# A change to a kernel

A Trainium2 kernel in raw Bass. Each change is traced through the code before it is run; then its result is given, and at the end why.

## The inputs

From the reference program:

~~~python
kernel_name = 'mk_seq_postln_d1_jaxref_r8_c7cab3'
_drawn_inputs = setup_inputs
def setup_inputs(seed: int=0):
    np.random.seed(seed)
    _w = jnp.asarray
    def _L0_attn_setup():
        import jax, jax.numpy as jnp
        import numpy as np
        B, S, D = (2, 256, 512)
        NH, NKV = (32, 8)
        HD = D // NH
        N_REP = NH // NKV
        key = jax.random.key(seed)
        ks = jax.random.split(key, 5)
        scale = 0.02
        return {'x': jax.random.normal(ks[0], (B, S, D), dtype=jnp.float32), 'wq': jax.random.normal(ks[1], (D, NH * HD), dtype=jnp.float32) * scale, 'wk': jax.random.normal(ks[2], (D, NKV * HD), dtype=jnp.float32) * scale, 'wv': jax.random.normal(ks[3], (D, NKV * HD), dtype=jnp.float32) * scale, 'wo': jax.random.normal(ks[4], (NH * HD, D), dtype=jnp.float32) * scale}
    _L0_attn_in = _L0_attn_setup()
    def _L0_ffn_setup():
        import jax, jax.numpy as jnp
        import numpy as np
        DIM = 512
        INTER = 1792
        SPARSITY = 32
        RANK = 16
        key = jax.random.key(seed)
        ks = jax.random.split(key, 5)
        B, T = (32, 1)
        x = jax.random.normal(ks[0], (B, T, DIM), dtype=jnp.float32)
        c1_w = jax.random.normal(ks[1], (RANK, DIM), dtype=jnp.float32) * (1.0 / np.sqrt(DIM))
        c2_w = jax.random.normal(ks[2], (INTER, RANK), dtype=jnp.float32) * (1.0 / np.sqrt(RANK))
        w1 = jax.random.normal(ks[3], (INTER, DIM), dtype=jnp.float32) * (1.0 / np.sqrt(DIM))
        w2t = jax.random.normal(ks[4], (INTER, DIM), dtype=jnp.float32) * (1.0 / np.sqrt(INTER))
        return {'x': x, 'c1_w': c1_w, 'c2_w': c2_w, 'w1': w1, 'w2t': w2t}
    _L0_ffn_in = _L0_ffn_setup()
    _d = {'L0_attn_x': _L0_attn_in['x'], 'L0_attn_wq': _L0_attn_in['wq'], 'L0_attn_wk': _L0_attn_in['wk'], 'L0_attn_wv': _L0_attn_in['wv'], 'L0_attn_wo': _L0_attn_in['wo'], 'L0_ffn_c1_w': _L0_ffn_in['c1_w'], 'L0_ffn_c2_w': _L0_ffn_in['c2_w'], 'L0_ffn_w1': _L0_ffn_in['w1'], 'L0_ffn_w2t': _L0_ffn_in['w2t']}
    _x0 = _d['L0_attn_x']
    _d['L0_attn_x'] = jax.random.normal(jax.random.fold_in(jax.random.key(seed), 1), (4, 512, 512), dtype=_x0.dtype)
    del _x0
    return _d
def setup_inputs(seed=0):
    import zlib
    import numpy as np
    out = dict(_drawn_inputs(seed))
    spreads = {}
    factors = {'L0_attn_wq': 6.906, 'L0_attn_wk': 6.764, 'L0_attn_wv': 3.314, 'L0_attn_wo': 3.225}
    for name, (base, spread) in spreads.items():
        noise = np.random.default_rng([zlib.crc32(name.encode()), seed]).standard_normal(out[name].shape)
        drawn = base * np.exp(spread * noise) if base else spread * noise
        out[name] = jnp.asarray(drawn.astype(out[name].dtype))
    for name, factor in factors.items():
        out[name] = (out[name] * factor).astype(out[name].dtype)
    return out
~~~

## The kernel

This version passes the check below. Parts that the changes do not touch are left out, as marked.

~~~python
import concourse.bass as bass
from concourse import mybir
from contextlib import ExitStack
F32 = mybir.dt.float32
F32R = mybir.dt.float32r
BF16 = mybir.dt.bfloat16
ALU = mybir.AluOpType
ACT = mybir.ActivationFunctionType
AX = mybir.AxisListType
P = 128
NB = 4
S = 512
D = 512
NH, NKV = 32, 8
HD = D // NH
REP = NH // NKV
KT = D // P
TT = S // P
KV = NKV * HD
INTER, BLK, RANK = 1792, 32, 16
MT = INTER // P
CH = 448
NC = INTER // CH
EPS = 1e-5
DMA = 16
STACK = 3 * HD
SHIFT = STACK
ROWS = STACK + 2
VW = 2 * HD
VG = NKV // 2
Q_UNIT = 2 * 2 * HD * 2 * S
K_UNIT = STACK * S
V_HALF = P * TT * VG * VW
SUMS = P * S
NU = NB * NKV
def _scratch(nc, name, n):
    return nc.dram_tensor(name, (n,), F32, kind="Internal").ap()
def _projection_memory(nc):
    with ExitStack() as ctx:
        sb = lambda name, shape, dt=F32: ctx.enter_context(nc.sbuf_tensor(name, shape, dt))
        WQ = D + 2 * KV
# ... lines 42 to 50 left out
def _attend(nc, x, xT, w_qkv, wo, c1, c2, w1, dram, x1, projection, keep):
# ... lines 52 to 55 left out
    QR = 4
    TASKS = REP + 2
    LAST = NB * TASKS
    FIRST_MAXIMA = LAST - 11
    with ExitStack() as ctx:
        sb = lambda name, shape, dt=F32: ctx.enter_context(nc.sbuf_tensor(name, shape, dt))
        sem = lambda name: ctx.enter_context(nc.semaphore(name))
        sems = lambda name, n: [sem(f"{name}{j}") for j in range(n)]
        ps = lambda name, shape: ctx.enter_context(nc.psum_tensor(name, shape, F32))
# ... lines 65 to 72 left out
        k_ = [sb(f"k{j}", [P, S], F32R) for j in range(QR)]
# ... lines 74 to 79 left out
        ps_max = [ps(f"ps_max{j}", [P, 2, S]) for j in range(2)]
# ... lines 81 to 89 left out
        unit_in, v_in, shift_in = sems("unit_in", QR), sems("v_in", 2), sems("shift_in", QR)
        max_mm, max_red = sem("max_mm"), sem("max_red")
        max_high, max_split, max_turned, shift_ready = (sem("max_high"), sem("max_split"),
                                                        sem("max_turned"), sem("shift_ready"))
# ... lines 94 to 104 left out
        LOADS = 6
        WO_AT = ((5, 0), (5, 2), (6, 0), (6, 2))
        HIGH_AT = ((3, 2), (3, 3), (4, 0), (4, 1))
        block = ctx.enter_context(nc.Block())
        def parts_out(m, j):
            return sum(3 if i % (REP + 1) == REP else 2 for i in range(m) if i % 3 == j)
        def maxima_at(b, s):
            at = 2 * (TASKS * b + s - FIRST_MAXIMA)
            return [divmod(i, 8) for i in range(at, at + 2) if 0 <= i < 16]
        def projections_done(eng):
            eng.wait_ge(evacuated, LAST)
            for j in range(3):
                eng.wait_ge(part_out[j], DMA * parts_out(NB * (REP + 1), j))
            eng.wait_ge(v_out, 2 * DMA * NB)
            eng.wait_ge(pre, 6)
        @block.sync
        def _(sp):
            def load_x(b, k):
                if b >= 2:
                    sp.wait_ge(x_split, KT * (b - 1))
                sp.dma_start(x_raw[b % 2][:, k], xT[b, k * P:(k + 1) * P]).then_inc(xt_in[b % 2][k], DMA)
            def store_projection(b, s):
                sp.wait_ge(evacuated, TASKS * b + s + 1)
                if s == 0:
                    for f in range(2):
                        at = (2 * b + f) * V_HALF
                        sp.dma_start(vs[at:at + V_HALF].rearrange("(p k g c) -> p k g c", p=P, k=TT, g=VG),
                                     v_new[:, :, f * VG:(f + 1) * VG]).then_inc(v_out, DMA)
                    return
                s -= 1
                j = ((REP + 1) * b + s) % 3
                h, l = part_h[j][:].bitcast(F32), part_l[j][:].bitcast(F32)
                if s < REP:
                    dst = qs[b * NKV * Q_UNIT:(b + 1) * NKV * Q_UNIT].rearrange(
                        "(g a s d j t) -> a j s g d t", g=NKV, a=2, s=2, d=HD, j=2)[s % 2, s // 2]
                    parts = (h, l)
                else:
                    dst = ks[b * NKV * K_UNIT:(b + 1) * NKV * K_UNIT].rearrange(
                        "(g s d t) -> s g d t", g=NKV, s=3, d=HD)
# ... lines 144 to 146 left out
            def load_unit(n):
                j, b = n % QR, n // NKV
                if n >= QR:
                    sp.wait_ge(pv_done, TT * (n - QR + 1))
                elif n == 0:
                    sp.wait_ge(ones_set, 2 * QR + 1)
                if n % NKV == 0:
                    for i in range(3):
                        sp.wait_ge(part_out[i], DMA * parts_out((b + 1) * (REP + 1), i))
                for a in range(2):
                    at = n * Q_UNIT + a * 2 * HD * 2 * S
                    for lo, rows in ((0, 2 * HD), (2 * HD, HD)):
                        sp.dma_start(q[j][64 * a + lo:64 * a + lo + rows].bitcast(F32),
                                     qs[at:at + rows * 2 * S].rearrange("(s j t) -> s j t", s=rows, j=2)
                                     ).then_inc(unit_in[j], DMA)
                    sp.dma_start(k_[j][64 * a:64 * a + STACK].bitcast(F32),
                                 ks[n * K_UNIT:(n + 1) * K_UNIT].rearrange("(s t) -> s t", t=S)
                                 ).then_inc(unit_in[j], DMA)
            def load_v(f):
                if f >= 2:
                    sp.wait_ge(pv_done, TT * VG * (f - 1))
                sp.wait_ge(v_out, 2 * DMA * (f // 2 + 1))
                sp.dma_start(v[f % 2][:].rearrange("p k g c -> p (k g c)"),
                             vs[f * V_HALF:(f + 1) * V_HALF].rearrange("(p c) -> p c", p=P)).then_inc(v_in[f % 2], DMA)
            def send_shift(n):
                sp.wait_ge(shift_ready, n + 1)
                for a in range(2):
                    sp.dma_start(q[n % QR][64 * a + SHIFT:64 * a + SHIFT + 2].bitcast(F32),
                                 shift[n % 2][4 * a:4 * a + 4].bitcast(F32)
                                 ).then_inc(shift_in[n % QR], DMA)
            def store_unit(n):
                sp.wait_ge(stage_ready, n + 1)
                sp.dma_start(sums[n * SUMS:(n + 1) * SUMS].rearrange("(p t) -> p t", p=P), stage[n % 2][:]
                             ).then_inc(stage_out[n % 2], DMA)
            def load_sums(n):
                b, g = n // NKV, n % NKV
                if g == 0 and b:
                    sp.wait_ge(att_split, REP * b)
                sp.wait_ge(stage_out[n % 2], DMA * (n // 2 + 1))
                src = sums[n * SUMS:(n + 1) * SUMS].rearrange("(r h d t) -> h d r t", r=REP, h=2, d=HD)
                sp.dma_start(att[HD * g:HD * (g + 1)], src[0]).then_inc(sums_in, DMA)
                sp.dma_start(den[HD * g:HD * (g + 1)], src[1, 0].rearrange("r (n t) -> r n t", t=P)
                             ).then_inc(sums_in, DMA)
            def spread_reciprocals(b):
                at = b * NH * S
                sp.wait_ge(inverted, b + 1)
                sp.dma_start(rden[at:at + NH * S].rearrange("(p t) -> p t", p=P), inv_den[:]).then_inc(rden_out, DMA)
                sp.wait_ge(rden_out, DMA * (b + 1))
                sp.dma_start(inv[:].rearrange("p r t -> p (r t)"),
                             rden[at:at + NH * S].rearrange("(g o t) -> g o t", g=NKV, o=1).broadcast_to(
                                 [NKV, HD, REP * S])).then_inc(inv_in, DMA)
            def load_residual(b, t):
                i = b * TT + t
                if i >= 2:
                    sp.wait_ge(y_ready, i - 1)
                sp.dma_start(x_sb[i % 2][:], x[i * P * D:(i + 1) * P * D].rearrange("(p d) -> p d", p=P)
                             ).then_inc(x_in[i % 2], DMA)
            def store_x1(b):
                sp.wait_ge(x1_ready, TT * (b + 1))
                sp.dma_start(x1[b * S * D:(b + 1) * S * D].rearrange("(t p d) -> p t d", t=TT, p=P),
                             y[:]).then_inc(x1_out, DMA)
            def load_f(t):
                if t < 2:
                    sp.wait_ge(y_ready, TT * (NB - 1))
                    sp.wait_ge(x1_out, DMA)
                else:
                    sp.wait_ge(turned_mm, t - 1)
                sp.dma_start(x_sb[t % 2][:], x1[t * P * D:(t + 1) * P * D].rearrange("(p d) -> p d", p=P)
                             ).then_inc(f_in[t % 2], DMA)
# ... lines 216 to 218 left out
            for k in range(KT):
                load_x(1, k)
            for b in range(NB):
                if b + 2 < NB:
                    for k in range(KT):
                        load_x(b + 2, k)
                for s in range(TASKS):
                    store_projection(b, s)
                    if b == NB - 1 and s == 2:
                        send_shift(0)
                if b == NB - 3:
                    for n in range(3):
                        load_unit(n)
                    load_v(0)
                    load_v(1)
            projections_done(sp)
            for n in range(NU):
                b, g = n // NKV, n % NKV
                if n:
                    store_unit(n - 1)
                if n + 3 < NU:
                    load_unit(n + 3)
                if g % VG == 1 and 1 < n // VG + 1 < 2 * NB:
                    load_v(n // VG + 1)
                if n + 1 < NU:
                    send_shift(n + 1)
                for t in range(TT):
                    if b and WO_AT[t][0] == g + 1:
                        load_residual(b - 1, t)
                for i in {2: (), 3: (), 4: (n - 4, n - 3, n - 2)}.get(g, (n - 2,)):
                    if i >= 0:
                        load_sums(i)
                if b and g == 2:
                    spread_reciprocals(b - 1)
                if b > 1 and g == 0:
                    store_x1(b - 2)
            load_f(0)
            load_f(1)
            store_unit(NU - 1)
            load_f(2)
            load_f(3)
            load_sums(NU - 2)
            load_sums(NU - 1)
            spread_reciprocals(NB - 1)
            store_x1(NB - 2)
            sp.wait_ge(x1_out, (NB - 1) * DMA)
        @block.gpsimd
        def _(pool):
            nc.gpsimd.memset(neg_half[:], -0.5).then_inc(powers_set, 1)
            nc.gpsimd.memset(c1_raw[:], 0.0).then_inc(pre_zero, 1)
            nc.gpsimd.memset(c2_raw[:], 0.0).then_inc(pre_zero, 1)
            pool.dma_start(wo_raw[:], wo.rearrange("(r p) n -> p r n", p=P)).then_inc(pre_in, DMA)
            pool.wait_ge(pre_zero, 2)
            for n in range(3):
                pool.dma_start(c1_raw[:, :, 32 * n:32 * n + RANK],
                               c1.rearrange("(k p) n -> p k n", p=P)).then_inc(pre_in, DMA)
                pool.dma_start(c2_raw[32 * n:32 * n + RANK, :], c2).then_inc(pre_in, DMA)
            pool.wait_ge(pre_in, 7 * DMA)
            nc.gpsimd.tensor_copy(wo_h[:], wo_raw[:]).then_inc(pre, 1)
# ... lines 278 to 287 left out
            def load_w1(i):
                if i >= 2:
                    pool.wait_ge(w1_low, i - 1)
                pool.dma_start(w1_raw[i % 2][:], w1_v[:, i // NC, (i % NC) * CH:(i % NC + 1) * CH]
                               ).then_inc(w1_in[i % 2], DMA)
# ... lines 293 to 315 left out
        def _(act):
            def high_x(b, k):
                act.wait_ge(xt_in[b % 2][k], DMA * (b // 2 + 1))
                if b >= 2 and k == 0:
                    act.wait_ge(projected, TASKS * (b - 1))
                nc.scalar.activation(x_h[b % 2][:, k], x_raw[b % 2][:, k], ACT.Copy).then_inc(x_high, 1)
            def turn_shift(n):
                act.wait_ge(max_turned, n + 1)
                if n >= 2:
                    act.wait_ge(shift_in[(n - 2) % QR], 2 * DMA * ((n - 2) // QR + 1))
                nc.scalar.activation(shift[n % 2][:], ps_x[0:8], ACT.Copy).then_inc(shift_ready, 1)
            def take_sums(n):
                act.wait_ge(pv_done, TT * (n + 1))
                if n >= 2:
                    act.wait_ge(stage_out[n % 2], DMA * (n // 2))
                nc.scalar.activation(stage[n % 2][:], ps_pv[:], ACT.Copy).then_inc(stage_ready, 1)
            def high_att(b, r):
                act.wait_ge(att_scaled, REP * b + r + 1)
                if b and r == 0:
                    act.wait_ge(wo_done, TT * b)
                nc.scalar.activation(att_h[:, r], att[:, r], ACT.Copy).then_inc(att_high, 1)
# ... lines 337 to 342 left out
            for b in range(NB):
                for s in range(1, TASKS):
# ... lines 345 to 350 left out
                    if b == NB - 1 and s == 2:
                        turn_shift(0)
                if b + 2 < NB:
                    for k in range(KT):
                        high_x(b + 2, k)
            for n in range(NU):
                b, g = n // NKV, n % NKV
                for kt in range(TT):
                    for r in range(REP):
                        i = (n * TT + kt) * REP + r
                        act.wait_ge(st_mm, i + 1)
                        if r == 0 and n * TT + kt >= 2:
                            act.wait_ge(pv_done, n * TT + kt - 1)
                        nc.scalar.activation(probs[kt % 2][:, r], ps_st[r % 2][:], ACT.Exp,
                                             scale=float(HD) ** -0.5).then_inc(exp_done, 1)
                        if b and r == 2 and (g, kt) in HIGH_AT:
                            high_att(b - 1, HIGH_AT.index((g, kt)))
                    if kt == 0:
                        if n:
                            take_sums(n - 1)
                        if n + 1 < NU:
                            turn_shift(n + 1)
            take_sums(NU - 1)
            for r in range(REP):
                high_att(NB - 1, r)
        @block.vector
        def _(dve):
            def low_x(b, k):
                dve.wait_ge(x_high, KT * b + k + 1)
                nc.vector.tensor_tensor(x_l[b % 2][:, k], x_raw[b % 2][:, k], x_h[b % 2][:, k].bitcast(F32),
                                        ALU.subtract).then_inc(x_split, 1)
            def row_max(n, i):
                dve.wait_ge(max_mm, 8 * n + i + 1)
                if n and i == 0:
                    dve.wait_ge(max_split, n)
                nc.vector.tensor_reduce(neg_max[:, i // 2, :, i % 2], ps_max[i % 2][:], AX.X, ALU.max,
                                        negate=True).then_inc(max_red, 1)
            def split_max(n):
                dve.wait_ge(max_red, 8 * (n + 1))
                if n:
                    dve.wait_ge(max_turned, n)
                nc.vector.tensor_copy(max_parts[:, :, :, 0], neg_max[:]).then_inc(max_high, 1)
                dve.wait_ge(max_high, n + 1)
                nc.vector.tensor_tensor(max_parts[:, :, :, 1], neg_max[:], max_parts[:, :, :, 0].bitcast(F32),
                                        ALU.subtract).then_inc(max_split, 1)
            def invert(b):
                dve.wait_ge(sums_in, 2 * DMA * NKV * (b + 1))
                if b:
                    dve.wait_ge(rden_out, DMA * b)
                nc.vector.reciprocal(inv_den[:], den[:]).then_inc(inverted, 1)
            def add_tile(b, t):
                i = b * TT + t
                dve.wait_ge(wo_done, i + 1)
                dve.wait_ge(x_in[i % 2], DMA * (i // 2 + 1))
                if b and t == 0:
                    dve.wait_ge(x1_out, DMA * b)
                nc.vector.tensor_tensor(y[:, t], ps_x[:], x_sb[i % 2][:], ALU.add).then_inc(y_ready, 1)
                dve.wait_ge(y_ready, i + 1)
                nc.vector.bn_stats(stats[:, t], y[:, t]).then_inc(stat_done, 1)
                dve.wait_ge(stat_done, i + 1)
                nc.vector.bn_aggr(mv[:, t], stats[:, t]).then_inc(aggr_done, 1)
            def variance(b):
                dve.wait_ge(aggr_done, TT * (b + 1))
                nc.vector.tensor_scalar(var[:], mv[:, :, 1], EPS, None, ALU.add).then_inc(var_ready, 1)
            def norm(b, t):
                dve.wait_ge(rstd_ready, b + 1)
                nc.vector.tensor_scalar(y[:, t], y[:, t], mv[:, t, 0:1], rstd[:, t:t + 1],
                                        ALU.subtract, ALU.mult).then_inc(x1_ready, 1)
            def evacuate(b, s):
                i = TASKS * b + s
                if s:
                    m = (REP + 1) * b + s - 1
                    dve.wait_ge(high_out, m + 1)
                    nc.vector.tensor_tensor(part_l[m % 3][:], bank[i % 3][:], part_h[m % 3][:].bitcast(F32),
                                            ALU.subtract).then_inc(evacuated, 1)
                else:
                    dve.wait_ge(projected, i + 1)
                    if b:
                        dve.wait_ge(v_out, 2 * DMA * b)
                    nc.vector.tensor_copy(v_new[:, :, :, 0:HD],
                                          bank[i % 3][:].rearrange("p (k g d) -> p k g d", k=TT, g=NKV)
                                          ).then_inc(evacuated, 1)
            for j in range(QR):
                for a in range(2):
                    nc.vector.memset(k_[j][64 * a + 32:64 * a + 64].bitcast(F32), 1.0).then_inc(ones_set, 1)
            nc.vector.memset(v_new[:, :, :, HD:VW], 1.0).then_inc(ones_set, 1)
            for k in range(KT):
# ... lines 438 to 443 left out
            for b in range(NB):
                for s in range(TASKS):
                    evacuate(b, s)
                    for n, i in maxima_at(b, s):
                        row_max(n, i)
                        if (n, i) == (0, 7):
                            split_max(0)
                if b + 2 < NB:
                    for k in range(KT):
                        low_x(b + 2, k)
            split_max(1)
            for n in range(NU):
                b, g = n // NKV, n % NKV
                if n + 2 < NU:
                    for i in range(8):
                        row_max(n + 2, i)
                        if b and (g, i) == (2, 0):
                            invert(b - 1)
                        if b and i % 2 and (g, i // 2) in WO_AT:
                            add_tile(b - 1, WO_AT.index((g, i // 2)))
                        if b and g == 7 and i >= 4:
                            norm(b - 1, i - 4)
                    split_max(n + 2)
                if b and g == 6:
                    if n + 2 >= NU:
                        for t in range(2, TT):
                            add_tile(b - 1, t)
                    variance(b - 1)
                if n == NU - 1:
                    for t in range(TT):
                        norm(b - 1, t)
            for t in range(TT):
                dst = [part[0][:, :, t * P:(t + 1) * P] for part in (xt_h, xt_l)]
                src = ps_max[t % 2][:, 0].rearrange("p (k t) -> p k t", k=KT)
                dve.wait_ge(turned_mm, t + 1)
                nc.vector.tensor_copy(dst[0], src).then_inc(turned_high, 1)
                dve.wait_ge(turned_high, t + 1)
                nc.vector.tensor_tensor(dst[1], src, dst[0].bitcast(F32), ALU.subtract).then_inc(turned, 1)
            invert(NB - 1)
            dve.wait_ge(turned_mm, TT + 1)
            nc.vector.tensor_copy(u[:], ps_max[0][0:80, 0]).then_inc(turned_high, 1)
            dve.wait_ge(turned_high, TT + 1)
            nc.vector.tensor_tensor(u[32:32 + RANK], ps_max[0][32:32 + RANK, 0],
                                    u[32:32 + RANK].bitcast(F32), ALU.subtract).then_inc(turned, 1)
            dve.wait_ge(inv_in, DMA * NB)
            for r in range(REP):
                nc.vector.tensor_tensor(att[:, r], att[:, r], inv[:, r], ALU.mult).then_inc(att_scaled, 1)
            for r in range(REP):
                dve.wait_ge(att_high, REP * (NB - 1) + r + 1)
                nc.vector.tensor_tensor(att_l[:, r], att[:, r], att_h[:, r].bitcast(F32), ALU.subtract
                                        ).then_inc(att_split, 1)
        @block.tensor
        def _(pe):
            def project(b, s):
                i = TASKS * b + s
                xs, ws = (x_h, x_h, x_l), (w_h, w_l, w_h)
                if i >= 3:
                    pe.wait_ge(evacuated, i - 2)
                for k in range(KT):
                    if s:
                        for n in range(3):
                            last = nc.tensor.matmul(bank[i % 3][:], ws[n][:, k, (s - 1) * P:s * P], xs[n][b % 2][:, k],
                                                    start=(k == 0 and n == 0), stop=(k == KT - 1 and n == 2))
                if s == 0:
                    for t in range(TT):
                        for k in range(KT):
                            if t == 0:
                                pe.wait_ge(x_split, KT * b + k + 1)
                                if b == 0:
                                    pe.wait_ge(w_split, k + 1)
                            for n in range(3):
                                last = nc.tensor.matmul(bank[i % 3][:, t * KV:(t + 1) * KV],
                                                        xs[n][b % 2][:, k, t * P:(t + 1) * P], ws[n][:, k, D + KV:],
                                                        start=(k == 0 and n == 0), stop=(k == KT - 1 and n == 2))
                last.then_inc(projected, 1)
            def scores(n, i):
                if i == 0:
                    pe.wait_ge(unit_in[n % QR], LOADS * DMA * (n // QR + 1))
                if 8 * n + i >= 2:
                    pe.wait_ge(max_red, 8 * n + i - 1)
                t, j = i // 2, i % 2
                for a in range(2):
                    last = nc.tensor.matmul(ps_max[i % 2][:, a],
                                            q[n % QR][64 * a:64 * a + STACK, j, t * P:(t + 1) * P],
                                            k_[n % QR][64 * a:64 * a + STACK, :], start=True, stop=True)
                last.then_inc(max_mm, 1)
            def turn_max(n):
                pe.wait_ge(max_split, n + 1)
                b, g = (n - 1) // NKV, (n - 1) % NKV
                tiles = TT * (b - 1) + sum(at <= (g, 0) for at in WO_AT)
                if tiles > 0:
                    pe.wait_ge(y_ready, tiles)
                if n >= 1:
                    pe.wait_ge(shift_ready, n)
                for t in range(TT):
                    last = nc.tensor.transpose(ps_x[0:8, t * P:(t + 1) * P],
                                               max_parts[:, t].rearrange("p a h j -> p (a h j)").bitcast(F32), ident[:])
                last.then_inc(max_turned, 1)
            def scores_t(n, kt, r):
                i = (n * TT + kt) * REP + r
                if kt == 0 and r == 0:
                    pe.wait_ge(shift_in[n % QR], 2 * DMA * (n // QR + 1))
                if i >= 2:
                    pe.wait_ge(exp_done, i - 1)
                else:
                    pe.wait_ge(evacuated, LAST - 2 + i)
                a, j = r % 2, r // 2
                nc.tensor.matmul(ps_st[r % 2][:], k_[n % QR][64 * a:64 * a + ROWS, kt * P:(kt + 1) * P],
                                 q[n % QR][64 * a:64 * a + ROWS, j, :], start=True, stop=True).then_inc(st_mm, 1)
            def weigh(n, kt):
                f, g = n // VG, n % VG
                pe.wait_ge(exp_done, (n * TT + kt + 1) * REP)
                if kt == 0 and n:
                    pe.wait_ge(stage_ready, n)
                elif kt == 0:
                    pe.wait_ge(evacuated, LAST)
                if kt == 0 and g == 0:
                    pe.wait_ge(v_in[f % 2], DMA * (f // 2 + 1))
                for r in range(REP):
                    last = nc.tensor.matmul(ps_pv[32 * r:32 * r + VW], v[f % 2][:, kt, g], probs[kt % 2][:, r],
                                            start=(kt == 0), stop=(kt == TT - 1))
                last.then_inc(pv_done, 1)
            def project_out(b, t, turns):
                i = b * TT + t
                if t == 0:
                    pe.wait_ge(att_split, REP * (b + 1))
                    if b == 0:
                        pe.wait_ge(pre, 6)
                if i:
                    pe.wait_ge(y_ready, i)
                pe.wait_ge(shift_ready, turns)
                for r in range(REP):
                    for n, (a, w) in enumerate(((att_h, wo_h), (att_h, wo_l), (att_l, wo_h))):
                        last = nc.tensor.matmul(ps_x[:], a[:, r, t * P:(t + 1) * P], w[:, r],
                                                start=(r == 0 and n == 0), stop=(r == REP - 1 and n == 2))
                last.then_inc(wo_done, 1)
            def turn_x(t):
                pe.wait_ge(f_in[t % 2], DMA * (t // 2 + 1))
                if t >= 2:
                    pe.wait_ge(turned, t - 1)
                elif t == 0:
                    pe.wait_ge(max_red, 8 * NU)
                for k in range(KT):
                    last = nc.tensor.transpose(ps_max[t % 2][:, 0, k * P:(k + 1) * P], x_sb[t % 2][:, k * P:(k + 1) * P],
                                               ident[:])
                last.then_inc(turned_mm, 1)
            for b in range(NB):
                for s in range(TASKS):
                    project(b, s)
                    for n, i in maxima_at(b, s):
                        scores(n, i)
                        if (n, i) == (1, 0):
                            turn_max(0)
            for n in range(NU):
                b, g = n // NKV, n % NKV
                for kt in range(TT):
                    scores_t(n, kt, 0)
                    if n + 2 < NU:
                        scores(n + 2, 2 * kt)
                    scores_t(n, kt, 1)
                    if kt or n:
                        weigh(*divmod(n * TT + kt - 1, TT))
                    if b and (g, kt) in WO_AT:
                        project_out(b - 1, WO_AT.index((g, kt)), min(NU, n + 1 + (kt > 0)))
                    scores_t(n, kt, 2)
                    if n + 2 < NU:
                        scores(n + 2, 2 * kt + 1)
                    scores_t(n, kt, 3)
                    if kt == 0 and n + 1 < NU:
                        turn_max(n + 1)
            turn_x(0)
            turn_x(1)
            weigh(NU - 1, TT - 1)
            turn_x(2)
            turn_x(3)
            pe.wait_ge(turned, TT)
            for k in range(KT):
                for i, (c, xx) in enumerate(((c1_h, xt_h), (c1_l, xt_h), (c1_h, xt_l))):
                    last = nc.tensor.matmul(ps_max[0][0:80, 0], c[:, k], xx[0][:, k],
                                            start=(k == 0 and i == 0), stop=(k == KT - 1 and i == 2))
            last.then_inc(turned_mm, 1)
def _feed_forward(nc, x, x1, out, w2, keep, ident16, first):
    w1_h, w1_l, c1_h, c1_l, c2_s, ident, xt_h, xt_l, u, wo_h, wo_l = keep
    att_h, att_l = xt_h[1], xt_l[1]
    U = TT
    W2_OWN = MT - REP
    marks = lambda c, t: TT + 1 + c * TT + t
    with ExitStack() as ctx:
        sb = lambda name, shape, dt=F32: ctx.enter_context(nc.sbuf_tensor(name, shape, dt))
        sem = lambda name: ctx.enter_context(nc.semaphore(name))
        ps = lambda name, shape, dt=F32: ctx.enter_context(nc.psum_tensor(name, shape, dt))
        w2_h = sb("w2_h", [P, W2_OWN, D], F32R)
        w2_l = sb("w2_l", [P, W2_OWN, D], F32R)
# ... lines 637 to 666 left out
        def slot_steps(b, m):
# ... lines 668 to 671 left out
            if b == 0:
                ahead = {8: (0, 1), 9: (2, 3), 10: (U, marks(0, 0)), 11: (marks(0, 1), marks(0, 2)),
                         12: (marks(0, 3),)}
                if 2 <= m < 2 + TT:
                    out.append(("wo", NB - 1, m - 2))
            else:
                ahead = {2: (0,), 3: (1,), 4: (2,), 5: (3,), **late}
            if b < NB - 1:
                out += [("prep", b + 1, s) for s in ahead.get(m, ())]
            return out
        ORDER = [("prep", 0, marks(0, t)) for t in range(TT)]
        ORDER += [step for b in range(NB) for m in range(MT) for step in slot_steps(b, m)]
        def w2_tile(own, late, m):
            return own[:, m] if m < W2_OWN else late[:, m - W2_OWN]
        def number(b, s, kind="prep"):
            return ORDER.index((kind, b, s)) if (kind, b, s) in ORDER else -1
        def halves(n):
            return sum(step[0] == "prep" for step in ORDER[:n + 1])
        @block.sync
        def _(sp):
            def load_x(b, t):
                i = b * TT + t
                if i >= TT + 2:
                    bb, tt = divmod(i - 2, TT)
                    sp.wait_ge(prep_mm, number(bb, tt) + 1)
                sp.dma_start(x_sb[t % 2][:], x1[i * P * D:(i + 1) * P * D].rearrange("(p d) -> p d", p=P)
                             ).then_inc(x_in[t % 2], DMA)
            def load_w2(m):
                if m >= 2:
                    sp.wait_ge(w2_low, m - 1)
                sp.dma_start(w2_raw[m % 2][:], w2[m * P:(m + 1) * P]).then_inc(w2_in[m % 2], DMA)
            def load_y(round_, src):
                if round_ > 1:
                    sp.wait_ge(out_sent, DMA * (round_ - 1))
                elif round_:
                    sp.wait_ge(x1_out, DMA)
                sp.dma_start(y[:], src.rearrange("(t p d) -> p t d", t=TT, p=P)).then_inc(y_in, DMA)
            def store(round_, dst, done):
                sp.wait_ge(out_ready, TT * (round_ + 1))
                sp.dma_start(dst.rearrange("(t p d) -> p t d", t=TT, p=P), y[:]).then_inc(done, DMA)
# ... lines 712 to 715 left out
            for b in range(NB):
                for m in range(MT):
                    if b == 0 and m + 2 < MT:
                        load_w2(m + 2)
                    at = 6 if b == 0 else 0
                    if b + 1 < NB and at <= m < at + TT:
                        load_x(b + 1, m - at)
                    if b == 0 and m == 8:
                        store(0, flat(x1, NB - 1), x1_out)
# ... lines 725 to 733 left out
        def _(pool):
            nc.gpsimd.memset(neg_half[:], -0.5).then_inc(half_set, 1)
            def low_w2(m):
                pool.wait_ge(w2_high, m + 1)
                nc.gpsimd.tensor_tensor(w2_tile(w2_l, wo_l, m), w2_raw[m % 2][:],
                                        w2_tile(w2_h, wo_h, m).bitcast(F32), ALU.subtract).then_inc(w2_low, 1)
            def low_g(b, m):
                i = b * MT + m
                pool.wait_ge(g_high, i + 1)
                if i >= 2:
                    pool.wait_ge(out_mm, i - 1)
                nc.gpsimd.tensor_tensor(g_l[m % 2][:], picked[m % 2][:], g_h[m % 2][:].bitcast(F32),
                                        ALU.subtract).then_inc(g_ready, 1)
            def root(round_):
                pool.wait_ge(var_ready, round_ + 1)
                nc.gpsimd.tensor_tensor(rstd[:], var[:], neg_half[:], ALU.pow).then_inc(rstd_ready, 1)
            pool.wait_ge(half_set, 1)
            low_w2(0)
            for b in range(NB):
                for m in range(MT):
                    low_g(b, m)
                    if b == 0 and m + 1 < MT:
                        low_w2(m + 1)
                    if m == (1 if b else 6):
                        root(b)
            root(NB)
        @block.scalar
        def _(act):
            def turn(b, m):
                i = b * MT + m
                act.wait_ge(mask_turned, i + 1)
                if i >= 2:
                    act.wait_ge(z_done, i - 1)
                nc.scalar.activation(mask_t[m % 2][:], ps_t[:], ACT.Copy).then_inc(mask_t_ready, 1)
            def relu(b, m):
                i = b * MT + m
                act.wait_ge(h_done, i + 1)
                if i >= 2:
                    act.wait_ge(picked_ready, i - 1)
                nc.scalar.activation(act_r[m % 2][:], ps_h[:], ACT.Relu).then_inc(relu_ready, 1)
            def high_g(b, m):
                i = b * MT + m
                act.wait_ge(picked_ready, i + 1)
                if i >= 2:
                    act.wait_ge(out_mm, i - 1)
                nc.scalar.activation(g_h[m % 2][:], picked[m % 2][:], ACT.Copy).then_inc(g_high, 1)
            def high_w2(m):
                act.wait_ge(w2_in[m % 2], DMA * (m // 2 + 1))
                if m == W2_OWN:
                    act.wait_ge(prep_mm, number(NB - 1, TT - 1, "wo") + 1)
                nc.scalar.activation(w2_tile(w2_h, wo_h, m), w2_raw[m % 2][:], ACT.Copy).then_inc(w2_high, 1)
# ... lines 785 to 795 left out
        def _(dve):
            def step(kind, b, s, bank):
# ... lines 798 to 822 left out
                else:
# ... lines 824 to 827 left out
                    if b and t == 0:
                        dve.wait_ge(mask_turned, MT * (b - 1) + min(MT, -(-(c + 1) * CH // P)))
                    nc.vector.tensor_tensor(
                        mask[:, t, c * CH:(c + 1) * CH].rearrange("p (n k) -> p n k", k=BLK), src,
                        top[t % 2][:].rearrange("p (n o) -> p n o", o=1).broadcast_to([P, CH // BLK, BLK]),
                        ALU.is_equal).then_inc(prep_done, 1)
            def pick(b, m):
                i = b * MT + m
                dve.wait_ge(z_done, i + 1)
                dve.wait_ge(relu_ready, i + 1)
                if i >= 2:
                    dve.wait_ge(g_ready, i - 1)
                nc.vector.scalar_tensor_tensor(picked[m % 2][:], ps_z[:], 1.0, act_r[m % 2][:], ALU.is_equal,
                                               ALU.mult).then_inc(picked_ready, 1)
            def add(b):
                dve.wait_ge(y_in, DMA * (b + 2))
                dve.wait_ge(out_mm, MT * (b + 1))
                for t in range(TT):
                    nc.vector.tensor_tensor(y[:, t], ps_out[t][:], y[:, t], ALU.add).then_inc(y_ready, 1)
            def statistics(b):
                for t in range(TT):
                    dve.wait_ge(y_ready, TT * b + t + 1)
                    nc.vector.bn_stats(stats[:, t], y[:, t]).then_inc(stat_done, 1)
                variance(b + 1)
            def variance(round_):
                for t in range(TT):
                    dve.wait_ge(stat_done, TT * round_ + t + 1)
                    nc.vector.bn_aggr(mv[:, t], stats[:, t]).then_inc(aggr_done, 1)
                dve.wait_ge(aggr_done, TT * (round_ + 1))
                nc.vector.tensor_scalar(var[:], mv[:, :, 1], EPS, None, ALU.add).then_inc(var_ready, 1)
            def norm(round_):
                dve.wait_ge(rstd_ready, round_ + 1)
                for t in range(TT):
                    nc.vector.tensor_scalar(y[:, t], y[:, t], mv[:, t, 0:1], rstd[:, t:t + 1],
                                            ALU.subtract, ALU.mult).then_inc(out_ready, 1)
# ... lines 863 to 886 left out
        def _(pe):
            def step(kind, b, s, bank, banks=1):
# ... lines 889 to 907 left out
                else:
# ... lines 909 to 911 left out
                    last = nc.tensor.matmul(bank[:, 0:CH], u[:, t * P:(t + 1) * P], c2_s[:, c * CH:(c + 1) * CH],
                                            start=True, stop=True)
                last.then_inc(prep_mm, 1)
            def turn_mask(b, m):
                i = b * MT + m
                pe.wait_ge(prep_done, number(b, marks(-(-(m + 1) * P // CH) - 1, TT - 1)) + 1)
                if i:
                    pe.wait_ge(mask_t_ready, i)
                for t in range(TT):
                    last = nc.tensor.transpose(ps_t[:, t * P:(t + 1) * P], mask[:, t, m * P:(m + 1) * P], ident16[:])
                last.then_inc(mask_turned, 1)
            def inner_up(b, m, ks):
                i = b * MT + m
# ... lines 925 to 933 left out
                if ks[-1] == KT - 1:
                    last.then_inc(h_done, 1)
            def first_marks(b, m):
                i = b * MT + m
                pe.wait_ge(mask_t_ready, i + 1)
                if i:
                    pe.wait_ge(picked_ready, i)
                nc.tensor.matmul(ps_z[:], first[:], mask_t[m % 2][:], start=True, stop=True).then_inc(z_done, 1)
            def inner_down(b, m, ts):
                i = b * MT + m
# ... lines 944 to 953 left out
                if ts[-1] == TT - 1:
                    last.then_inc(out_mm, 1)
            for t in range(TT):
                step("prep", 0, marks(0, t), (ps_prep, ps_z, ps_h)[t % 3], 3)
# ... lines 958 to 977 left out
def _constants(nc, ident, ident16, first):
    with ExitStack() as ctx:
        step = ctx.enter_context(nc.semaphore("const_step"))
        ones = ctx.enter_context(nc.sbuf_tensor("const_f", [P, P], F32))
# ... lines 982 to 1002 left out
def build(nc, x, xT, w_qkv, wo, c1, c2, w1, w2, out):
# ... lines 1004 to 1007 left out
    with ExitStack() as ctx:
        sb = lambda name, shape, dt=F32: ctx.enter_context(nc.sbuf_tensor(name, shape, dt))
# ... lines 1010 to 1024 left out
def kernel(L0_attn_x, L0_attn_wq, L0_attn_wk, L0_attn_wv, L0_attn_wo, L0_ffn_c1_w, L0_ffn_c2_w, L0_ffn_w1,
# ... lines 1026 to 1040 left out
    args = [nc.dram_tensor(name, a.shape, mybir.dt.from_np(a.dtype), kind="ExternalInput").ap()
            for name, a in arrays.items()]
    out = nc.dram_tensor("out", (NB * S * D,), F32, kind="ExternalOutput").ap()
# ... lines 1044 to 1047 left out
~~~

## The check

Each version is built for the chip and then run in the instruction-level simulator with its race detector on. The run must end, and the outputs must be finite and agree with the reference within bounds. A version can fail by a data race, a semaphore race, a deadlock, NaN or inf, wrong values, a read of memory that it has not written, or a refusal by the build. The simulator fills memory that was never written with NaN and refuses most reads of bytes that still belong to an earlier tile. The race detector takes semaphore waits and drains, with what follows from them, as order. Queue order serves between TensorE's matmuls and transposes, except in the row-tile case below; on another engine it does not order a compute instruction's write after an earlier compute instruction's read, whatever the distance. It also counts as data races, when nothing orders them, two engines on one PSUM bank and 32-partition quadrant, reads included; two matmuls from different row tiles of one tiling mode into one bank and quadrant; and two Pool instructions in which different Q7 cores both read or both write the same 16 partitions, the cores being counted from each operand's start partition. A wait on an engine's compute instruction covers its earlier compute instructions. Most reads of SBUF or PSUM bytes last written under another tensor's name are refused, padding included.

## Change 1, to the kernel above

~~~diff
--- before.py
+++ after.py
@@ -245,6 +245,8 @@
                 for t in range(TT):
                     if b and WO_AT[t][0] == g + 1:
                         load_residual(b - 1, t)
+                for t in range(TT if n == NU - 1 else 0):
+                    load_f(t)
                 for i in {2: (), 3: (), 4: (n - 4, n - 3, n - 2)}.get(g, (n - 2,)):
                     if i >= 0:
                         load_sums(i)
@@ -252,11 +254,7 @@
                     spread_reciprocals(b - 1)
                 if b > 1 and g == 0:
                     store_x1(b - 2)
-            load_f(0)
-            load_f(1)
             store_unit(NU - 1)
-            load_f(2)
-            load_f(3)
             load_sums(NU - 2)
             load_sums(NU - 1)
             spread_reciprocals(NB - 1)
@@ -368,8 +366,8 @@
                     if kt == 0:
                         if n:
                             take_sums(n - 1)
-                        if n + 1 < NU:
-                            turn_shift(n + 1)
+                    if kt == 1 and n + 1 < NU:
+                        turn_shift(n + 1)
             take_sums(NU - 1)
             for r in range(REP):
                 high_att(NB - 1, r)
@@ -459,7 +457,7 @@
                         row_max(n + 2, i)
                         if b and (g, i) == (2, 0):
                             invert(b - 1)
-                        if b and i % 2 and (g, i // 2) in WO_AT:
+                        if b and i % 2 == 0 and (g, i // 2) in WO_AT:
                             add_tile(b - 1, WO_AT.index((g, i // 2)))
                         if b and g == 7 and i >= 4:
                             norm(b - 1, i - 4)
@@ -516,21 +514,23 @@
                                                         xs[n][b % 2][:, k, t * P:(t + 1) * P], ws[n][:, k, D + KV:],
                                                         start=(k == 0 and n == 0), stop=(k == KT - 1 and n == 2))
                 last.then_inc(projected, 1)
-            def scores(n, i):
-                if i == 0:
-                    pe.wait_ge(unit_in[n % QR], LOADS * DMA * (n // QR + 1))
-                if 8 * n + i >= 2:
-                    pe.wait_ge(max_red, 8 * n + i - 1)
+            def scores(n, i, a):
+                if n >= NU:
+                    return
+                if a == 0:
+                    if i == 0:
+                        pe.wait_ge(unit_in[n % QR], LOADS * DMA * (n // QR + 1))
+                    if 8 * n + i >= 2:
+                        pe.wait_ge(max_red, 8 * n + i - 1)
                 t, j = i // 2, i % 2
-                for a in range(2):
-                    last = nc.tensor.matmul(ps_max[i % 2][:, a],
-                                            q[n % QR][64 * a:64 * a + STACK, j, t * P:(t + 1) * P],
-                                            k_[n % QR][64 * a:64 * a + STACK, :], start=True, stop=True)
-                last.then_inc(max_mm, 1)
+                mm = nc.tensor.matmul(ps_max[i % 2][:, a], q[n % QR][64 * a:64 * a + STACK, j, t * P:(t + 1) * P],
+                                      k_[n % QR][64 * a:64 * a + STACK, :], start=True, stop=True)
+                if a == 1:
+                    mm.then_inc(max_mm, 1)
             def turn_max(n):
                 pe.wait_ge(max_split, n + 1)
                 b, g = (n - 1) // NKV, (n - 1) % NKV
-                tiles = TT * (b - 1) + sum(at <= (g, 0) for at in WO_AT)
+                tiles = TT * (b - 1) + sum(at <= (g, 1) for at in WO_AT)
                 if tiles > 0:
                     pe.wait_ge(y_ready, tiles)
                 if n >= 1:
@@ -591,31 +591,31 @@
                 for s in range(TASKS):
                     project(b, s)
                     for n, i in maxima_at(b, s):
-                        scores(n, i)
+                        scores(n, i, 0)
+                        scores(n, i, 1)
                         if (n, i) == (1, 0):
                             turn_max(0)
+            scores(2, 0, 0)
             for n in range(NU):
                 b, g = n // NKV, n % NKV
                 for kt in range(TT):
                     scores_t(n, kt, 0)
-                    if n + 2 < NU:
-                        scores(n + 2, 2 * kt)
+                    scores(n + 2, 2 * kt, 1)
                     scores_t(n, kt, 1)
                     if kt or n:
                         weigh(*divmod(n * TT + kt - 1, TT))
                     if b and (g, kt) in WO_AT:
-                        project_out(b - 1, WO_AT.index((g, kt)), min(NU, n + 1 + (kt > 0)))
+                        project_out(b - 1, WO_AT.index((g, kt)), min(NU, n + 1 + (kt > 1)))
+                    if n == NU - 1:
+                        turn_x(kt)
                     scores_t(n, kt, 2)
-                    if n + 2 < NU:
-                        scores(n + 2, 2 * kt + 1)
+                    scores(n + 2, 2 * kt + 1, 0)
                     scores_t(n, kt, 3)
-                    if kt == 0 and n + 1 < NU:
+                    scores(n + 2, 2 * kt + 1, 1)
+                    scores(*divmod(8 * (n + 2) + 2 * kt + 2, 8), 0)
+                    if kt == 1 and n + 1 < NU:
                         turn_max(n + 1)
-            turn_x(0)
-            turn_x(1)
             weigh(NU - 1, TT - 1)
-            turn_x(2)
-            turn_x(3)
             pe.wait_ge(turned, TT)
             for k in range(KT):
                 for i, (c, xx) in enumerate(((c1_h, xt_h), (c1_l, xt_h), (c1_h, xt_l))):
~~~

### Trace

1. The hunks, in order.
 - Sync, unit loop: `load_f(0..3)` are issued in iteration n == NU-1 = 31, after the residual loads and before `load_sums`. They touch x_sb, f_in and waits on y_ready, x1_out and turned_mm.
 - Sync, after the loop: the four old `load_f` calls go.
 - Scalar: `turn_shift(n + 1)` moves from kt == 0 to kt == 1 (ps_x, shift, shift_ready).
 - Vector: `add_tile` runs after even i rather than odd i (ps_x, y, y_ready).
 - Tensor: `scores(n, i, a)` is split into halves. The waits are on a == 0 and the max_mm increment on a == 1.
 - Tensor: `turn_max` counts tiles up to `(g, 1)`.
 - Tensor, first loop: both halves are called in turn, and `scores(2, 0, 0)` is added before the unit loop.
 - Tensor, unit loop: the halves are interleaved, `turn_max` moves to kt == 1, the `project_out` turns use `kt > 1`, and `turn_x(kt)` runs in unit 31 before `scores_t(n, kt, 2)`.
 - Tensor, tail: the old `turn_x` calls go.

2. Split scores: does each half see its bank free? Number the pairs N = 8n+i; slot N%2 of ps_max holds two banks, one per a.
 - First trip: `scores(2,0,0)` has N = 16 and waits max_red >= 15. That is the reduction of N = 14, the last reader of slot 0.
 - Unit 0, kt 0: a=1 of N=16, then a=0 of N=17 (max_red >= 16), a=1 of 17, and a=0 of N=18 (max_red >= 17, so N=16 is reduced).
 - `row_max` waits max_mm, which only the a=1 half increments. The Trainium skill (TensorE) states that matmuls start and complete in program order, so a=0 is finished as well.
 - Each half has start and stop in its own bank, with row position 64a fixed per bank, so different row tiles never share one.

3. Does the early head of the next unit stall? At unit n, kt 3, the call is `scores(n+3, 0, 0)`, which waits unit_in for n+3.
 - Sync iteration n issues `load_unit(n+3)` after `store_unit(n-1)`. The former waits pv_done >= 4n, and `weigh(n-1,3)` at unit n, kt 0 gives it.
 - stage_ready n comes from `take_sums(n-1)` in unit n, kt 0, whose four exponentials the tensor queue has fed by then.
 - Middle trip n = 10: `load_unit(13)` needs pv_done 40, reached at kt 0, and the wait stands at kt 3.
 - Last trip: n = 29, kt 3 gives unit 32 and returns. This closes without a cycle.

4. The shift path one step later. `turn_max(n+1)` at unit n, kt 1 needs max_split n+2, from `split_max(n+1)` in vector iteration n-1.
 - Scalar `turn_shift(n+1)` at kt 1 comes after exponentials already fed by `scores_t(n,1,3)`, which precedes `turn_max` on the tensor queue.
 - `send_shift(n+1)` then feeds unit n+1's wait on shift_in. The q rows it writes belong to unit n+1, and `scores_t(n+1)` waits for both transfers. No cycle here.

5. ps_x shared by `turn_max` and `project_out`.
 - At (5,0) `project_out` waits shift_ready n+1, meaning `turn_shift(n)` has read ps_x. At (5,2) it waits n+2, and `turn_shift(n+1)` is at kt 1 of the same unit.
 - `turn_max` at the end of (5,1) counts WO_AT entries up to (5,1), one tile, and `add_tile` 0 follows vector i = 0.
 - At (6,1) it counts three, and tile 2 is read after i = 0 there; for unit 30 it is read in the `g == 6` block instead.
 - `project_out(2,3)` at (30,2) waits y_ready 11, which the first call of that block supplies. All these accesses are ordered.

6. `add_tile` on even i: does the vector queue wait for a projection behind a score that needs the vector queue? At (5,0) `row_max(n+2,0)` needs the a=1 half issued before `project_out`. The projection is therefore ahead of any score that waits for the next reduction. Good.

7. Unit 31 on the tensor queue. kt 0 issues `scores_t(31,0,0)`, `scores_t(31,0,1)`, `weigh(30,3)`, then `turn_x(0)`, and only then `scores_t(31,0,2)`. `turn_x(0)` begins with `pe.wait_ge(f_in[t % 2], DMA * (t // 2 + 1))`, that is f_in[0] >= 16. Who supplies it? Only `load_f(0)`.

8. Where is `load_f(0)`? In sync iteration n = 31, which opens with `store_unit(n - 1)`, that is `sp.wait_ge(stage_ready, 31)`. `load_unit` and `send_shift` are skipped there, so `load_f(0)` stands behind this wait.

9. Who makes stage_ready 31? Increments come one per `take_sums`, and the 31st is `take_sums(30)`, on Scalar in unit 31 under `if kt == 0`. That `if` is at the level of the kt loop, after the whole `for r in range(REP)`. Scalar must therefore first pass r = 2, whose wait is `act.wait_ge(st_mm, i + 1)` with i = 31·16 + 2 = 498, so st_mm >= 499.

10. st_mm 499 is the increment of `scores_t(31,0,2)`, behind `turn_x(0)` on the tensor queue. The cycle:
 - tensor waits f_in[0] >= 16;
 - sync waits stage_ready >= 31;
 - scalar waits st_mm >= 499;
 - the matmul that would give 499 is queued after the tensor wait.

11. Can anything break it? x_in is a separate semaphore from f_in in the printed lines, and no other printed line increments f_in or issues `load_f`. `weigh(30,3)` does complete and pv_done reaches 124, which satisfies `take_sums(30)`'s own wait, but Scalar is still at r = 2. The timing of the DMAs does not matter. In the old order the `turn_x` calls came after all `scores_t` of unit 31, so Scalar could always reach `take_sums(30)`.

12. The other `turn_x` waits. max_red >= 256 at t = 0 is met after unit 29's scores. For t = 2 the wait is turned >= 1, given by Vector after its norms of batch 2, and those rest on rstd_ready from var_ready in unit 30. The Pool lines are left out and are not needed for the finding. x_sb itself is protected by y_ready 12 and, for t >= 2, by turned_mm.

13. Weighing. The interleaved scores, moved shift and moved tile add all close on semaphores. The move of `turn_x` into unit 31 makes a wait cycle across the tensor, scalar and sync queues on every schedule, with no earlier race found. The forecast is that the kernel runs up to unit 31, kt 0 and then stands still.

Verdict before the run: it deadlocks (chance of passing: 3 in 100).

### Result

The version deadlocked.

~~~text
DeadlockException: Deadlock detected!
simulate(): machine quiescent with 15 timeline(s) still parked — deadlock:
  Core 0: PE waits for SP, SP waits for ACT, ACT waits for PE.
  Core 0: PE is stuck at I-6711 (EventSemaphore, just before kernel.py:587): f_in0 (Sem172) is 0 and must be >= 16. SP I-738 (DMACopy, kernel.py:214) would add 16, but comes 2 instructions after I-735, where
~~~

## Trying a fix

Steps 7 to 10 hold this fault: f_in0 is 0 and must be >= 16, PE before SP before ACT before PE. The add of 16 is `load_f(0)` on SP, behind `store_unit(30)`; the message is cut before naming SP's wait. The loads have to precede that store.

~~~diff
--- before.py
+++ after.py
@@ -235,4 +235,6 @@
             for n in range(NU):
                 b, g = n // NKV, n % NKV
+                for t in range(TT if n == NU - 1 else 0):
+                    load_f(t)
                 if n:
                     store_unit(n - 1)
@@ -246,6 +248,4 @@
                     if b and WO_AT[t][0] == g + 1:
                         load_residual(b - 1, t)
-                for t in range(TT if n == NU - 1 else 0):
-                    load_f(t)
                 for i in {2: (), 3: (), 4: (n - 4, n - 3, n - 2)}.get(g, (n - 2,)):
                     if i >= 0:
~~~

The first two loads need y_ready 12 and x1_out 16, both from before unit 31. The last two need turned_mm 1 and 2, from `turn_x(0)` and `turn_x(1)`, so `store_unit(30)` is held until kt 1; `take_sums(31)` needs only stage_out of unit 29, and `weigh(31, 0)` only stage_ready. The main risk is `turn_x(2)`, which needs Vector past its norms and so the left-out Pool lines, and whatever shares memory with xt_h. Chance of passing: 84 in 100.

The patched version passed the check.

The patch cures the ring on the printed queues; it was not run on a chip. It adds more order than needed: "The loads have to precede that store" holds for `load_f(0)` alone, and `store_unit(30)` now also stands behind the wait for turned_mm 2. Starting `turn_x` at kt 1, behind the four `scores_t` of kt 0, would also open the ring; that was not run. The forecast's "only" is false: `take_sums(31)` also needs pv_done 128, `weigh(31, 0)` exp_done 500. Its risk in left-out lines did not show.

## Why change 1 failed

The rule comes from the code: a blocking wait must not stand ahead, on its own queue, of work that its increment depends on. In the earlier passing kernel the stage_ready wait also preceded the loads, but every `turn_x` followed the last `scores_t`. A chip would hang too: the Trainium skill on debugging hangs lists unsatisfiable semaphore waits as a usual cause.

The trace in hindsight. The forecast was right, and steps 7 to 10 decided it. Their numbers recount, as do those of steps 3 and 12: load_unit(13) needs pv_done 40, and max_red is 256. The message settles step 11's question about another source of f_in: it names the SP load as the one that would add 16. Step 12 touches Pool lines that are left out, and the finding does not rest on them. The trace named no second fault. The race-free readings of the other hunks are supported by the pass of the patched version, which keeps those hunks; none of them was run alone.

To carry over. When a consumer is moved earlier in one engine's queue, follow its wait to the producing queue, list the waits standing ahead of the producer there, and check that none needs work that now stands behind the consumer.
